# A change to a kernel

A Trainium2 kernel in raw Bass. Each change is traced through the code before it is run; then its result is given, and at the end why.

## The inputs

The reference program's inputs, by name, type and shape:

~~~text
x: float32 [16, 512, 128]
adj: float32 [512, 512]
L0_gnn_alpha_train: float32 [512]
L0_gnn_w: float32 [128, 128]
L0_gnn_d: float32 [128]
L0_gnn_fc_in_w: float32 [128, 128]
L0_gnn_fc_in_b: float32 [128]
L1_gnn_W_lin: float32 [128, 128]
L1_gnn_W_val: float32 [128, 128]
L1_gnn_a: float32 [4, 32]
L1_gnn_W_out: float32 [128, 128]
L1_gnn_src: int32 [256]
L1_gnn_dst: int32 [256]
~~~

## The kernel

This version passes the check below. Parts that the changes do not touch are left out, as marked.

~~~python
from contextlib import ExitStack
from math import comb
import concourse.bass as bass
from concourse import mybir
ALU = mybir.AluOpType
ACT = mybir.ActivationFunctionType
AX_X = mybir.AxisListType.X
F32 = mybir.dt.float32
F32R = mybir.dt.float32r
BF16 = mybir.dt.bfloat16
I32 = mybir.dt.int32
U32 = mybir.dt.uint32
P = 128
STEPS = 8
DT = 1.0 / STEPS
POW = 3
LN_EPS = 1e-5
LOG_EPS = 1e-8
SLOPE = 0.2
FAR = -1e30
LEAST = -3e38
def gnn_two_layers(nc, x, adj, alpha, w, d, fc_w, fc_b, W_lin, W_val, a, W_out, src, dst, out):
    B, N, D = x.shape
    E = src.shape[0]
    HEADS, DH = a.shape
    NT = N // P
    ET = E // P
    GB = 4
    NG = B // GB
    W = GB * D
    GH = GB * HEADS
    BLOCKS = (STEPS + POW) // POW
    assert D == P and N == NT * P and E == 2 * P and NT == 4 and BLOCKS == 3 and W == 512
    with ExitStack() as ctx:
        def sb(name, shape, dt=F32, where=ctx):
            return where.enter_context(nc.sbuf_tensor(name, shape, dt))
        def sem(name):
            return ctx.enter_context(nc.semaphore(name))
        X = sb("X", [P, NG, GB, NT, D])
        MT = [sb(f"MT{j}_{k}", [P, NT, N], F32R) for j in (1, 2, 3) for k in ("hi", "lo")]
        M1h, M1l, M2h, M2l, M3h, M3l = MT
        Zh = sb("Zh", [P, POW, BLOCKS * D], F32R)
        Zl = sb("Zl", [P, POW, BLOCKS * D], F32R)
        TB = sb("TB", [P, NT, D])
# ... lines 45 to 48 left out
        ident = sb("ident", [P, P])
# ... lines 50 to 57 left out
        lnw = sb("lnw", [P, 6, GB * NT])
        nodecol = sb("nodecol", [P, NT])
        scol_col = sb("scol_col", [P, NT])
        ccol = sb("ccol", [P, NT])
# ... lines 62 to 76 left out
        with ExitStack() as early:
            A = sb("A", [P, NT, N], F32, early)
            Mf = sb("Mf", [P, NT, NT, P], F32, early)
            Mh = sb("Mh", [P, NT, NT, P], F32R, early)
            Ml = sb("Ml", [P, NT, NT, P], F32R, early)
            stack = sb("stack", [P, STEPS + 1, 2 * D + 1], F32, early)
            wraw = sb("wraw", [P, 4, D], F32, early)
# ... lines 84 to 106 left out
        wT, wTd, R = feat[:, 0, :], feat[:, 1, :], feat[:, 2, :]
        zt = vv[:, :, :].rearrange("p b e -> p (b e)")
        urow = zt[0:POW, 0:N]
        nodegrid = lrt[:, :]
        egrid = lr[:, 0:E]
        idgrid = lr[:, E:E + P]
        small = lr[:, 3 * P:3 * P + 32]
# ... lines 114 to 123 left out
        picked = lr[:, 3 * P + 108:3 * P + 108 + ET]
        def ztk(k):
            return zt[:, k * D:(k + 1) * D] if k < STEPS else feat[:, 3, :]
        def ccols(i):
            return small[:, 22 + POW * i:22 + POW * (i + 1)]
        bank = [ctx.enter_context(nc.psum_tensor(f"bank{i}", [P, 512], F32)) for i in range(8)]
        PV, PZ, PA, PL = bank[0:2], bank[2:4], bank[4:6], bank[6:8]
        VB = PV + PA[1:2]
        names = """ld_adj ld_alpha ld_w ld_stack ld_cols ld_idx ld_l1 ld_a vv_free iota_done
            sig_done m_step m_done m_hi m_lo mt_mm mt_hi mt_lo z_step r_mm r_sb st_mm st_sb
            zt_done zt_mm zk_hi zk_lo ln1_step ln1_var ln1_std ln1_done w_mm3 w_hi w_lo id_done
            tb_step tb_mm u_sb bb_sb tb_hi tb_lo tb_out tb_added
            ed_step ed_mm ed_sb ed_flat ed_pick ed_picked ed_log ed_done lg_mm
            x0_c x0_t x0_hi x0_lo v_mm v_hi v_lo z_mm z_hi z_lo a1_mm a1_sum c_hi c_lo a2_mm a2_out
            ln2_step ln2_var ln2_std h_t h_hi h_lo g_mm g_hi g_lo u_mm u_t u_lr q_mm q_cp e_mm
            soft_step e_shift e_exp att_full att_hi attn_ready bc_mm av_f av_hi av_lo y_mm y_hi y_lo s_mm s_out stored
            """.split()
        S = type("Semaphores", (), {n: sem(n) for n in names})
        x_loaded = [sem(f"x_loaded{g}") for g in range(NG)]
        x_d = x.rearrange("(g b) (p t) d -> g p b t d", b=GB, t=NT)
        out_d = out.rearrange("(g b) (p t) d -> g p b t d", b=GB, t=NT)
        def xg(g, b=None, t=None):
            v = X[:, bass.ds(g, 1), :, :, :]
            if t is None:
                return v[:, :, b, :, :].rearrange("p o t d -> p (o t) d")
# ... lines 149 to 151 left out
        def ht(t):
            return (lrt if t % 2 else lr)[:, :]
        def gather_bank(b, last):
            return (PL + PV if last else PL + PL)[b][:, :]
# ... lines 156 to 159 left out
        def weighted(p):
            return (Gh[:, 0, :], Gl[:, 0, :]) if p else (
                avh[:, :, :].rearrange("p b e -> p (b e)"), avl[:, :, :].rearrange("p b e -> p (b e)"))
        def leaked(p, last):
            return B1[:, 0, :] if last and p else lr[:, :]
        def sloped(p, last):
            return B1[:, 1, :] if last and p else lrt[:, :]
        def project_banks(p, last):
            return PV if last and p else PL
        def part(t):
            return slice(t * P, (t + 1) * P)
        block = ctx.enter_context(nc.Block())
        @block.sync
        def _(sp):
            sp.dma_start(A[:, :, :], adj.rearrange("(p t) m -> p t m", t=NT)).then_inc(S.ld_adj, 16)
            for g in range(NG):
                if g == 1:
                    sp.wait_ge(S.ld_stack, 32)
                sp.dma_start(X[:, g, :, :, :], x_d[g]).then_inc(x_loaded[g], 16)
            for i, e in enumerate((src, dst)):
                sp.dma_start(irow[:, i, :], e.partition_broadcast(P)).then_inc(S.ld_idx, 16)
                sp.dma_start(icol[:, i, :], e.rearrange("(p t) -> p t", t=ET)).then_inc(S.ld_idx, 16)
            with sp.Fori(0, NG - 1) as g:
                sp.wait_ge(S.s_out, g * NT + NT)
                sp.dma_start(out_d[bass.ds(g, 1)].rearrange("o p b t d -> (o p) b t d"),
                             X[:, bass.ds(g, 1), :, :, :].rearrange("p o b t d -> p (o b) t d")).then_inc(S.stored, 16)
            for t in range(NT):
                sp.wait_ge(S.s_out, (NG - 1) * NT + t + 1)
                sp.dma_start(out_d[NG - 1][:, :, t, :], X[:, NG - 1, :, t, :]).then_inc(S.stored, 16)
            sp.wait_ge(S.stored, 16 * (NG - 1 + NT))
        @block.gpsimd
        def _(pool):
            exact = dict(allow_small_or_imprecise_dtypes=True)
            pool.iota(idgrid, [[1, P]], base=0, channel_multiplier=-1, **exact).then_inc(S.iota_done, 1)
            pool.iota(nodecol[:, :], [[1, NT]], base=0, channel_multiplier=NT, **exact).then_inc(S.iota_done, 1)
            pool.iota(nodegrid, [[1, NT], [NT, P]], base=0, channel_multiplier=0, **exact).then_inc(S.iota_done, 1)
            pool.iota(egrid, [[1, E]], base=0, channel_multiplier=0, **exact).then_inc(S.iota_done, 1)
            pool.iota(small[:, 8:8 + ET], [[1, ET]], base=0, channel_multiplier=ET, **exact).then_inc(S.iota_done, 1)
            pool.iota(small[:, 12:12 + HEADS], [[-DH, HEADS]], base=0, channel_multiplier=1, **exact).then_inc(S.iota_done, 1)
            pool.iota(sel.rearrange("p b (h e) -> p b h e", h=HEADS), [[HEADS, GB], [1, HEADS], [0, DH]],
                      base=0, channel_multiplier=-1, **exact).then_inc(S.iota_done, 1)
            pool.memset(apad[:, :, :], 0.0).then_inc(S.iota_done, 1)
            pool.wait_ge(S.ed_flat, 1)
            for t in range(ET):
                pool.indirect_dma_start(
                    picked[:, t:t + 1], None, adj.rearrange("n (m o) -> (n m) o", o=1),
                    bass.IndirectOffsetOnAxis(ap=flat[:, t:t + 1], axis=0)).then_inc(S.ed_picked, 16)
            def add_bias(g):
                for t in range(NT):
                    if t == 0:
                        pool.wait_ge(S.z_lo, g * (GB * NT) + GB * NT)
                    pool.tensor_tensor(xg(g, None, t), xg(g, None, t), TB[:, t:t + 1, :].to_broadcast([P, GB, D]),
                                       ALU.add).then_inc(S.tb_added, 1)
            def x0_norm(g, b):
                pool.wait_ge(S.x0_lo, g * GB + b)
                n = g * (GB * NT) + b * NT
                xb = xg(g, b)
                xo = xt[:, :].rearrange("p (t d) -> p t d", t=NT)
                pool.tensor_tensor(xo, xb, mean1[:, bass.ds(n, NT), None].to_broadcast([P, NT, D]), ALU.subtract).then_inc(S.x0_c, 1)
                pool.wait_ge(S.x0_c, n_made(g, b))
                pool.tensor_tensor(xo, xo, rstd1[:, bass.ds(n, NT), None].to_broadcast([P, NT, D]), ALU.mult).then_inc(S.x0_t, 1)
            def n_made(g, b):
                return g * GB + b - (GB + 1)
            def body(g, last):
                x0_norm(g, 2)
                x0_norm(g, 3)
                if not last:
                    x0_norm(g + 1, 0)
                add_bias(g)
                if not last:
                    x0_norm(g + 1, 1)
            pool.wait_ge(S.tb_out, 1)
            add_bias(0)
            with pool.Fori(1, NG - 1) as g:
                body(g, False)
            body(NG - 1, True)
        @block.tensor
        def _(pe):
            def product(o, ah, al, bh, bl, start, stop):
                pe.matmul(o, ah, bh, start=start, stop=False)
                pe.matmul(o, ah, bl, start=False, stop=False)
                return pe.matmul(o, al, bh, start=False, stop=stop)
            def setup_features():
                pe.wait_ge(S.id_done, 1)
                pe.wait_ge(S.ld_w, 16)
                pe.transpose(PZ[0][:, 0:P], wraw[:, 0, :], ident[:, :]).then_inc(S.r_mm, 1)
                pe.wait_ge(S.r_sb, 2)
                pe.matmul(PZ[0][:, P:2 * P], wTd, wT, start=True, stop=True).then_inc(S.r_mm, 1)
            def setup_power(i):
                if i == 1:
                    pe.wait_ge(S.ld_stack, 32)
                    pe.wait_ge(S.r_sb, 3)
                else:
                    pe.wait_ge(S.st_sb, i - 1)
                pe.matmul(PZ[1][:, 0:2 * D + 1], R, stack[:, i - 1, :], start=True, stop=True).then_inc(S.st_mm, 1)
            def setup_transposes():
                for c in range(NT):
                    if c == 0:
                        pe.wait_ge(S.m_done, NT)
                    for t in range(NT):
                        mm = pe.transpose((PV + PA)[c][:, part(t)], Mf[:, t, c, :], ident[:, :])
                    mm.then_inc(S.mt_mm, 1)
            def setup_square(j, inh, inl):
                pe.wait_ge(S.m_lo, 1)
                pe.wait_ge(S.mt_lo, NT * (j - 1))
                for c in range(NT):
                    if j == 2:
                        setup_power(2 * c + 2)
                        if c < NT - 1:
                            setup_power(2 * c + 3)
                    elif c == 1:
                        pe.wait_ge(S.v_lo, 2 * POW)
                    for t in range(NT):
                        mm = product((PA + PL)[c][:, :], Mh[:, t, c, :], Ml[:, t, c, :], inh[:, t, :], inl[:, t, :],
                                     t == 0, t == NT - 1)
                    mm.then_inc(S.mt_mm, 1)
            def setup_z():
                for k in range(STEPS + 1):
                    if k == 0:
                        pe.wait_ge(S.zt_done, 1)
                        pe.wait_ge(S.w_lo, 1)
                    if k >= 2:
                        pe.wait_ge(S.zk_lo, k - 1)
                    pe.transpose(PZ[k % 2][:, 0:P], ztk(k), ident[:, :]).then_inc(S.zt_mm, 1)
            def setup_weights():
                pe.wait_ge(S.ld_l1, 48)
                for i in range(3):
                    mm = pe.transpose(PZ[0][:, part(i)], wraw[:, 1 + i, :], ident[:, :])
                mm.then_inc(S.w_mm3, 1)
            def setup_bias_rows():
                pe.wait_ge(S.tb_step, 3)
                pe.wait_ge(S.w_lo, 1)
                pe.wait_ge(S.mt_lo, 2 * NT)
                n = 0
                for j, parts in enumerate(([onesr[:, :]], [M1h, M1l], [M2h, M2l])):
                    for m in parts:
                        for t in range(NT if j else 1):
                            rhs = m[:, t, :] if j else onesr[:, :]
                            mm = pe.matmul(PL[0][:, :], rowsel[:, j, :], rhs, start=(n == 0), stop=(n == 4 * NT))
                            n += 1
                mm.then_inc(S.tb_mm, 1)
                pe.wait_ge(S.mt_lo, 3 * NT)
                for i in range(BLOCKS):
                    mm = pe.transpose(PL[1][0:POW, part(i)], ccols(i), ident[:, :])
                mm.then_inc(S.tb_mm, 1)
            def setup_bias_blocks():
                pe.wait_ge(S.u_sb, 2)
                for t in range(NT):
                    if t >= 2:
                        pe.wait_ge(S.bb_sb, t - 1)
                    pe.matmul(PL[t % 2][:, 0:BLOCKS * D], urow[:, part(t)], crow[:, :], start=True, stop=True).then_inc(S.tb_mm, 1)
            def setup_bias_cube(r):
                if r == 0:
# ... lines 313 to 329 left out
            def setup_logs():
# ... lines 331 to 333 left out
                mm.then_inc(S.lg_mm, 1)
            def powers(g, b, j0=0, j1=POW):
                n = g * GB + b
                if j0 == 0:
                    pe.wait_ge(S.x0_lo, n + 1)
                xs = b % 2
                for j in range(j0, j1):
                    i = g * (GB * POW) + (b * POW + j)
                    o = VB[j]
                    if not (type(g) is int and g == 0 and b == 0):
                        pe.wait_ge(S.v_lo, i - 2)
                        if b == 0 and j == 2:
                            pe.wait_ge(S.a2_out, g * NT)
                    elif j == 2:
                        pe.wait_ge(S.mt_lo, 2 * NT)
                    for t in range(NT):
                        if j == 0:
                            pe.matmul(o[:, part(t)], x0h[:, xs, t, :], identr[:, :], start=True, stop=False)
                            mm = pe.matmul(o[:, part(t)], x0l[:, xs, t, :], identr[:, :], start=False, stop=True)
                        else:
                            mh, ml = (M1h, M1l) if j == 1 else (M2h, M2l)
                            mm = product(o[:, :], x0h[:, xs, t, :], x0l[:, xs, t, :], mh[:, t, :], ml[:, t, :],
                                         t == 0, t == NT - 1)
                    mm.then_inc(S.v_mm, 1)
            def blocks(g, b):
                for t in range(NT):
                    i = g * (GB * NT) + (b * NT + t)
                    if type(g) is int and g == 0 and b == 0 and t < 2:
                        pe.wait_ge(S.zk_lo, STEPS + 1)
                    else:
                        pe.wait_ge(S.z_lo, i - 1)
                    o = PZ[t % 2][:, 0:BLOCKS * D]
                    for j in range(POW):
                        if t == 0:
                            pe.wait_ge(S.v_lo, g * (GB * POW) + (b * POW + j + 1))
                        mm = product(o, Vh[:, b % 2, j, part(t)], Vl[:, b % 2, j, part(t)], Zh[:, j, :], Zl[:, j, :],
                                     j == 0, j == POW - 1)
                    mm.then_inc(S.z_mm, 1)
# ... lines 372 to 448 left out
                    pe.matmul(PL[t % 2][:, :], scat[:, r, part(t)], Gh[:, r, :], start=(r == 0), stop=False)
                    mm = pe.matmul(PL[t % 2][:, :], scat[:, r, part(t)], Gl[:, r, :], start=False, stop=(r == ET - 1))
                mm.then_inc(S.s_mm, 1)
            def first_body():
                powers(0, 0)
                powers(0, 1)
                setup_square(3, M2h, M2l)
                setup_z()
                blocks(0, 0)
                setup_bias_rows()
                powers(0, 2)
                setup_bias_blocks()
                blocks(0, 1)
                setup_bias_cube(0)
                powers(0, 3)
                setup_bias_cube(1)
                blocks(0, 2)
                setup_edges()
                blocks(0, 3)
                for stage in (1, 2):
                    for t in range(NT):
                        cube(0, t, stage)
                        if stage == 2 and t == 1:
                            setup_logs()
# ... lines 473 to 502 left out
                        scatter(l, t - 1)
                for t in range(0 if last else NT - 1, NT):
                    scatter(l, t)
            setup_features()
            setup_power(1)
            setup_transposes()
            setup_square(2, M1h, M1l)
            setup_weights()
            first_body()
            with pe.Fori(1, NG - 1) as g:
                body(g, False)
            body(NG - 1, True)
            l = NG - 1
# ... lines 516 to 528 left out
        def _(act):
            def copy(o, i):
                return act.activation(o, i, ACT.Copy)
            def x0_round(g, b):
                n = g * GB + b
                act.wait_ge(S.x0_t, n + 1)
                if not (type(g) is int and g == 0 and b < 2):
                    act.wait_ge(S.v_mm, n * POW - POW)
                act.activation(x0h[:, b % 2, :, :].rearrange("p t d -> p (t d)"), xt[:, :], ACT.Relu).then_inc(S.x0_hi, 1)
            def powers(g, b, j0=0, j1=POW):
                n = g * GB + b
                for j in range(j0, j1):
                    act.wait_ge(S.v_mm, g * (GB * POW) + (b * POW + j + 1))
                    if j == 0 and not (type(g) is int and g == 0 and b < 2):
                        act.wait_ge(S.z_mm, n * NT - NT)
                    copy(Vh[:, b % 2, j, :], VB[j][:, :]).then_inc(S.v_hi, 1)
            def blocks(g, b, t0=0, t1=NT):
                for t in range(t0, t1):
                    act.wait_ge(S.z_mm, g * (GB * NT) + (b * NT + t + 1))
                    if b == 0 and t == 0:
                        if type(g) is int and g == 0:
                            act.wait_ge(S.mt_mm, 3 * NT)
                            act.wait_ge(S.tb_step, 2)
                            act.wait_ge(S.zt_done, 1)
                        else:
                            act.wait_ge(S.c_lo, g * NT)
                            act.wait_ge(S.a1_mm, g * NT)
                    copy(B1[:, t, part(b)], PZ[t % 2][:, D:2 * D])
                    copy(B2h[:, t, part(b)], PZ[t % 2][:, 2 * D:3 * D]).then_inc(S.z_hi, 1)
# ... lines 558 to 562 left out
            def second_std(g):
                act.wait_ge(S.ln2_var, g + 1)
                act.activation(lnw[:, 4, :], lnw[:, 3, :], ACT.Sqrt).then_inc(S.ln2_std, 1)
# ... lines 566 to 575 left out
            def project(g, p, last=False):
# ... lines 577 to 579 left out
                act.wait_ge(S.q_mm, g * 2 + (p + 1))
                copy(vv[:, 2 * p:2 * p + 2, :].rearrange("p b e -> p (b e)"), qb[:, :]).then_inc(S.q_cp, 1)
            def exponent(g):
                act.wait_ge(S.e_shift, g + 1)
                act.activation(sm[2][:, :], sm[1][:, :], ACT.Exp).then_inc(S.e_exp, 1)
            def attention_round(g):
                act.wait_ge(S.att_full, g + 1)
                copy(atth[:, :], sm[1][:, :]).then_inc(S.att_hi, 1)
            def weigh(g, p, last=False):
                act.wait_ge(S.av_f, g * 2 + (p + 1))
                copy(weighted(p)[0],
                     vv[:, 2 * p:2 * p + 2, :].rearrange("p b e -> p (b e)")).then_inc(S.av_hi, 1)
            def edge_out(g, t):
                if t == 0:
                    act.wait_ge(S.y_mm, g * 2 + 2)
                copy(Gh[:, t, :], PL[t][:, :]).then_inc(S.y_hi, 1)
            def setup():
                act.dma_start(small[:, 0:NT], alpha.rearrange("(p t) -> p t", t=NT)).then_inc(S.ld_alpha, 16)
                act.dma_start(wraw[:, 0, :], w).then_inc(S.ld_w, 16)
                act.dma_start(small[:, 4:5], d.rearrange("(p o) -> p o", o=1)).then_inc(S.ld_cols, 16)
                act.dma_start(stack[:, 0, 0:D], fc_w).then_inc(S.ld_stack, 16)
                act.dma_start(stack[:, 0, 2 * D:2 * D + 1], fc_b.rearrange("(p o) -> p o", o=1)).then_inc(S.ld_stack, 16)
                act.dma_start(small[:, 5:6], a.rearrange("h (e o) -> (h e) o", o=1)).then_inc(S.ld_a, 16)
                for i, m in enumerate((W_lin, W_val, W_out)):
                    act.dma_start(wraw[:, 1 + i, :], m).then_inc(S.ld_l1, 16)
                act.wait_ge(S.ld_alpha, 16)
                act.activation(small[:, 16:16 + NT], small[:, 0:NT], ACT.Sigmoid).then_inc(S.sig_done, 1)
                for c in range(NT):
                    if c == 0:
                        stack_copy(1)
                    act.wait_ge(S.mt_mm, c + 1)
                    copy(M1h[:, c, :], (PV + PA)[c][:, :]).then_inc(S.mt_hi, 1)
                act.wait_ge(S.m_done, NT)
                copy(Mh[:, :, :, :].rearrange("p t c q -> p (t c q)"), Mf[:, :, :, :].rearrange("p t c q -> p (t c q)")).then_inc(S.m_hi, 1)
                stack_copy(2)
                stack_copy(3)
                act.wait_ge(S.ln1_var, 1)
                act.activation(lnw[:, 4, :], lnw[:, 3, :], ACT.Sqrt).then_inc(S.ln1_std, 1)
                for c in range(NT):
                    if c:
                        stack_copy(2 * c + 2)
                        if c < NT - 1:
                            stack_copy(2 * c + 3)
                    square_copy(2, c)
                    if c < 2:
                        x0_round(0, c)
                act.wait_ge(S.w_mm3, 1)
                for i, m3 in enumerate((linh, valh, outh)):
                    copy(m3[:, :], PZ[0][:, part(i)]).then_inc(S.w_hi, 1)
            def stack_copy(i):
                act.wait_ge(S.st_mm, i)
                copy(stack[:, i, :], PZ[1][:, 0:2 * D + 1]).then_inc(S.st_sb, 1)
            def square_copy(j, c):
                act.wait_ge(S.mt_mm, NT * (j - 1) + c + 1)
                copy((M2h if j == 2 else M3h)[:, c, :], (PA + PL)[c][:, :]).then_inc(S.mt_hi, 1)
            def first_std(g):
                act.wait_ge(S.ln1_var, g + 1)
                act.activation(lnw[:, 4, :], lnw[:, 3, :], ACT.Sqrt).then_inc(S.ln1_std, 1)
            def setup_z():
                for k in range(STEPS + 1):
                    act.wait_ge(S.zt_mm, k + 1)
                    copy(Zh[:, k % POW, part(k // POW)], PZ[k % 2][:, 0:P]).then_inc(S.zk_hi, 1)
            def setup_bias_rows():
                act.wait_ge(S.tb_mm, 1)
                copy(urow, PL[0][0:POW, :]).then_inc(S.u_sb, 1)
                act.wait_ge(S.tb_mm, 2)
                copy(crow[:, :], PL[1][0:POW, 0:BLOCKS * D]).then_inc(S.u_sb, 1)
            def setup_bias_blocks():
                for t in range(NT):
                    act.wait_ge(S.tb_mm, 3 + t)
                    copy(bb[:, t, :], PL[t % 2][:, 0:BLOCKS * D]).then_inc(S.bb_sb, 1)
                act.wait_ge(S.bb_sb, NT)
                copy(tbh[:, :, :], bb[:, :, 2 * D:3 * D]).then_inc(S.tb_hi, 1)
            def setup_bias_again():
                act.wait_ge(S.tb_step, 4)
                copy(tbh[:, :, :], TB[:, :, :]).then_inc(S.tb_hi, 1)
            def setup_logs():
                act.wait_ge(S.ed_log, 1)
                act.activation(picked[:, :], picked[:, :], ACT.Ln).then_inc(S.ed_pick, 1)
            def first_body():
                powers(0, 0)
                powers(0, 1)
                for c in range(NT):
                    square_copy(3, c)
                x0_round(0, 2)
                setup_z()
                for t in range(NT):
                    blocks(0, 0, t, t + 1)
                setup_bias_rows()
                first_std(1)
                powers(0, 2)
                x0_round(0, 3)
                setup_bias_blocks()
                blocks(0, 1)
                first_std(2)
                powers(0, 3, 0, 1)
                setup_bias_again()
                powers(0, 3, 1, 3)
                x0_round(1, 0)
                blocks(0, 2)
                first_std(3)
                blocks(0, 3)
                for t in range(NT):
                    middle(0, t)
                setup_logs()
                x0_round(1, 1)
                second_std(0)
# ... lines 687 to 747 left out
        def _(dve):
            def tt(o, x_, y_, op):
                return dve.tensor_tensor(o, x_, y_, op)
            def ts(o, x_, s1, s2, op0, op1=None):
                return dve.tensor_scalar(o, x_, s1, s2, op0, op1) if op1 is not None else dve.tensor_scalar(o, x_, s1, s2, op0)
            def stt(o, x_, s, y_, op0, op1):
                return dve.scalar_tensor_tensor(out=o, in0=x_, scalar=s, in1=y_, op0=op0, op1=op1)
            def low(o, v, hi):
                return tt(o, v, hi.bitcast(F32), ALU.subtract)
# ... lines 757 to 781 left out
            NORM_STEPS = 8
            def first_stats(g, b):
                if b == 0:
                    dve.wait_ge(x_loaded[g], 16)
                for t in range(NT):
                    mm = dve.bn_stats(stats[:, b * NT + t, :], X[:, g, b, t, :])
                if b == GB - 1:
                    mm.then_inc(S.ln1_done, 1)
            def first_mean(g):
                dve.wait_ge(S.ln1_done, g + 1)
                n = GB * NT
                norm_mean(g * NORM_STEPS, S.ln1_step, S.ln1_var, mean1[:, g * n:(g + 1) * n])
            def first_rstd(g):
                n = GB * NT
                norm_rstd(g, g * NORM_STEPS, S.ln1_step, S.ln1_std, rstd1[:, g * n:(g + 1) * n])
            def x0_norm(g, b):
                n = g * GB + b
                if not (type(g) is int and n == 0):
                    dve.wait_ge(S.x0_lo, n)
                for t in range(NT):
                    n = g * (GB * NT) + (b * NT + t)
                    mm = ts(xt[:, part(t)], xg(g, b, t), mean1[:, bass.ds(n, 1)], rstd1[:, bass.ds(n, 1)],
                            ALU.subtract, ALU.mult)
                mm.then_inc(S.x0_t, 1)
            def x0_low(g, b):
                dve.wait_ge(S.x0_hi, g * GB + (b + 1))
                stt(x0l[:, b % 2, :, :].rearrange("p t d -> p (t d)"), xt[:, :], 0.0,
                    x0h[:, b % 2, :, :].rearrange("p t d -> p (t d)").bitcast(F32), ALU.max, ALU.subtract).then_inc(S.x0_lo, 1)
            def powers(g, b, j0=0, j1=POW):
                for j in range(j0, j1):
                    dve.wait_ge(S.v_hi, g * (GB * POW) + (b * POW + j + 1))
                    low(Vl[:, b % 2, j, :], VB[j][:, :], Vh[:, b % 2, j, :]).then_inc(S.v_lo, 1)
            def blocks(g, b, t0=0, t1=NT):
                for t in range(t0, t1):
                    dve.wait_ge(S.z_hi, g * (GB * NT) + (b * NT + t + 1))
                    tt(xg(g, b, t), PZ[t % 2][:, 0:D], xg(g, b, t), ALU.add)
                    low(B2l[:, t, part(b)], PZ[t % 2][:, 2 * D:3 * D], B2h[:, t, part(b)]).then_inc(S.z_lo, 1)
# ... lines 819 to 837 left out
            def second_rstd(g):
                norm_rstd(g, g * L2 + NT, S.ln2_step, S.ln2_std, norm2[:, 1, :])
# ... lines 840 to 857 left out
            SOFT = 7
            def scan(o, mask, v, first, op0, op1):
                return dve.tensor_tensor_scan(o, mask, v, first, op0, op1)
# ... lines 861 to 883 left out
            def attention_low(g):
                dve.wait_ge(S.att_hi, g + 1)
                low(attl[:, :], sm[1][:, :], atth[:, :]).then_inc(S.attn_ready, 1)
            def weigh(g, p):
                dve.wait_ge(S.bc_mm, g * 2 + (p + 1))
                v = vv[:, 2 * p:2 * p + 2, :].rearrange("p b e -> p (b e)")
                tt(v, PZ[p][:, :], v, ALU.mult).then_inc(S.av_f, 1)
            def weigh_low(g, p, last=False):
                dve.wait_ge(S.av_hi, g * 2 + (p + 1))
                hi_, lo_ = weighted(p)
                low(lo_, vv[:, 2 * p:2 * p + 2, :].rearrange("p b e -> p (b e)"), hi_).then_inc(S.av_lo, 1)
            def edge_out(g, t):
                dve.wait_ge(S.y_hi, g * ET + (t + 1))
                low(Gl[:, t, :], PL[t][:, :], Gh[:, t, :]).then_inc(S.y_lo, 1)
            def second_layer(g, t):
                dve.wait_ge(S.s_mm, g * NT + (t + 1))
                tt(xg(g, None, t), PL[t % 2][:, :].rearrange("p (b d) -> p b d", b=GB), xg(g, None, t), ALU.add).then_inc(S.s_out, 1)
            def setup():
                dve.wait_ge(S.iota_done, 1)
                ts(ident[:, :], idgrid, 0.0, None, ALU.is_equal).then_inc(S.id_done, 1)
                ts(stack[:, 0, D:2 * D], idgrid, 0.0, None, ALU.is_equal).then_inc(S.r_sb, 1)
                ts(identr[:, :], idgrid, 0.0, None, ALU.is_equal)
                dve.wait_ge(S.sig_done, 1)
                ts(scol_col[:, :], small[:, 16:16 + NT], DT / 2, None, ALU.mult)
                ts(ccol[:, :], small[:, 16:16 + NT], -DT / 2, 1.0 - DT, ALU.mult, ALU.add).then_inc(S.m_step, 1)
                dve.wait_ge(S.ld_cols, 16)
                ts(small[:, 20:21], small[:, 4:5], 0.0, 1.0, ALU.max, ALU.min).then_inc(S.z_step, 1)
                dve.wait_ge(S.r_mm, 1)
                dve.wait_ge(S.z_step, 1)
                ts(wTd, PZ[0][:, 0:P], small[:, 20:21], DT, ALU.mult, ALU.mult)
                dve.tensor_copy(wT, PZ[0][:, 0:P]).then_inc(S.r_sb, 1)
                dve.wait_ge(S.iota_done, 3)
                dve.wait_ge(S.m_step, 1)
                dve.wait_ge(S.ld_adj, 16)
                for t in range(NT):
                    m = Mf[:, t, :, :].rearrange("p c q -> p (c q)")
                    ts(m, nodegrid, nodecol[:, t:t + 1], ccol[:, t:t + 1], ALU.is_equal, ALU.mult).then_inc(S.m_step, 1)
                for t in range(NT):
                    dve.wait_ge(S.m_step, 2 + t)
                    stt(Mf[:, t, :, :], A[:, t, :].rearrange("p (q c) -> p c q", c=NT), scol_col[:, t:t + 1],
                        Mf[:, t, :, :], ALU.mult, ALU.add).then_inc(S.m_done, 1)
                dve.wait_ge(S.r_mm, 2)
                dve.tensor_copy(R, PZ[0][:, P:2 * P]).then_inc(S.r_sb, 1)
                for c in range(NT):
                    dve.wait_ge(S.mt_hi, c + 1)
                    low(M1l[:, c, :], (PV + PA)[c][:, :], M1h[:, c, :]).then_inc(S.mt_lo, 1)
                dve.wait_ge(S.m_hi, 1)
                low(Ml[:, :, :, :].rearrange("p t c q -> p (t c q)"), Mf[:, :, :, :].rearrange("p t c q -> p (t c q)"),
                    Mh[:, :, :, :].rearrange("p t c q -> p (t c q)")).then_inc(S.m_lo, 1)
                dve.wait_ge(S.iota_done, 8)
                ts(selr[:, :, :], sel, 0.0, None, ALU.is_equal).then_inc(S.vv_free, 1)
                for b in range(GB):
                    first_stats(0, b)
                first_mean(0)
                first_rstd(0)
                for c in range(NT):
                    if c < 2:
                        x0_norm(0, c)
                    square_low(2, c)
                    if c < 2:
                        x0_low(0, c)
                dve.wait_ge(S.w_hi, 3)
                for i, (lo_, hi_) in enumerate(((linl, linh), (vall, valh), (outl, outh))):
                    mm = low(lo_[:, :], PZ[0][:, part(i)], hi_[:, :])
                mm.then_inc(S.w_lo, 1)
            def square_low(j, c):
                dve.wait_ge(S.mt_hi, (j - 1) * NT + c + 1)
                lo_, hi_ = (M2l, M2h) if j == 2 else (M3l, M3h)
                low(lo_[:, c, :], (PA + PL)[c][:, :], hi_[:, c, :]).then_inc(S.mt_lo, 1)
            def setup_zt(i):
                if i < 0:
                    dve.wait_ge(S.st_sb, STEPS)
                    dve.wait_ge(S.vv_free, 1)
                    for k in range(STEPS + 1):
                        last = ts(ztk(k), stack[:, STEPS - k, 0:D], float(comb(STEPS, k)), None, ALU.mult)
                else:
                    dve.wait_ge(S.z_step, i + 2)
                    for k in range(STEPS - i):
                        last = stt(ztk(k), stack[:, i, D:2 * D], DT * comb(i + k, k), ztk(k), ALU.mult, ALU.add)
                last.then_inc(S.z_step if i < STEPS - 1 else S.zt_done, 1)
            def setup_ccols():
                for k in range(STEPS + 1):
                    mm = ts(ccols(k // POW)[:, k % POW:k % POW + 1], stack[:, STEPS - k, 2 * D:2 * D + 1],
                            float(comb(STEPS, k)), None, ALU.mult)
                mm.then_inc(S.tb_step, 1)
            def setup_z():
                for k in range(STEPS + 1):
                    dve.wait_ge(S.zk_hi, k + 1)
                    low(Zl[:, k % POW, part(k // POW)], PZ[k % 2][:, 0:P], Zh[:, k % POW, part(k // POW)]).then_inc(S.zk_lo, 1)
            def setup_ones():
                dve.wait_ge(S.tb_step, 1)
                dve.memset(onesr[:, :].bitcast(F32), 1.0)
                for j in range(POW):
                    mm = dve.memset(rowsel[:, j, :].bitcast(F32), 0.0)
                mm.then_inc(S.tb_step, 1)
                for j in range(POW):
                    if j == 0:
                        dve.wait_ge(S.tb_step, 2)
                    mm = dve.memset(rowsel[:, j, j:j + 1].bitcast(F32), 1.0 if j else 1.0 / P)
                mm.then_inc(S.tb_step, 1)
            def setup_bias_first():
                dve.wait_ge(S.tb_hi, 1)
                low(tbl[:, :, :], bb[:, :, 2 * D:3 * D], tbh[:, :, :]).then_inc(S.tb_lo, 1)
            def setup_bias_again():
                dve.wait_ge(S.tb_mm, 3 + NT)
                tt(TB[:, :, :], PL[0][:, :].rearrange("p (t d) -> p t d", t=NT), bb[:, :, D:2 * D], ALU.add).then_inc(S.tb_step, 1)
                dve.wait_ge(S.tb_hi, 2)
                low(tbl[:, :, :], TB[:, :, :], tbh[:, :, :]).then_inc(S.tb_lo, 1)
            def setup_bias_last():
                dve.wait_ge(S.tb_mm, 4 + NT)
                tt(TB[:, :, :], PL[1][:, :].rearrange("p (t d) -> p t d", t=NT), bb[:, :, 0:D], ALU.add).then_inc(S.tb_out, 1)
            def setup_edges_rank(step):
                if step == 0:
                    dve.wait_ge(S.ld_idx, 64)
                    dve.tensor_copy(rowf[:, :], irow[:, 0, :])
                    dve.tensor_copy(colf, icol.rearrange("p s t -> p t s")).then_inc(S.ed_step, 1)
# ... lines 1000 to 1058 left out
            def setup_logs_out():
                dve.wait_ge(S.lg_mm, 1)
                dve.tensor_copy(lgrow[:, :], PL[0][0:GH, 0:E]).then_inc(S.ed_done, 1)
            def first_body():
                setup_zt(-1)
# ... lines 1064 to 1076 left out
                setup_ccols()
                powers(0, 1, 2, 3)
                square_low(3, 0)
                square_low(3, 1)
                x0_norm(0, 2)
                square_low(3, 2)
                square_low(3, 3)
                x0_low(0, 2)
                setup_z()
                setup_ones()
                for t in range(NT):
                    blocks(0, 0, t, t + 1)
                    first_stats(1, t)
                first_mean(1)
                powers(0, 2, 0, 1)
                first_rstd(1)
# ... lines 1093 to 1250 left out
def kernel(x, adj, L0_gnn_alpha_train, L0_gnn_w, L0_gnn_d, L0_gnn_fc_in_w, L0_gnn_fc_in_b,
# ... lines 1252 to 1260 left out
    for name, value in given.items():
        v = np.ascontiguousarray(value)
        arrays[f"in_{name}"] = v
        args.append(nc.dram_tensor(f"in_{name}", v.shape, mybir.dt.from_np(v.dtype), kind="ExternalInput").ap())
    out = nc.dram_tensor("out", arrays["in_x"].shape, F32, kind="ExternalOutput").ap()
# ... lines 1266 to 1268 left out
~~~

## The check

Each version is built for the chip and then run in the instruction-level simulator with its race detector on. The run must end, and the outputs must be finite and agree with the reference within bounds. A version can fail by a data race, a semaphore race, a deadlock, NaN or inf, wrong values, a read of memory that it has not written, or a refusal by the build. The simulator fills memory that was never written with NaN and refuses most reads of bytes that still belong to an earlier tile.

## Change 1, to the kernel above

~~~diff
--- before.py
+++ after.py
@@ -129,8 +129,8 @@
         bank = [ctx.enter_context(nc.psum_tensor(f"bank{i}", [P, 512], F32)) for i in range(8)]
         PV, PZ, PA, PL = bank[0:2], bank[2:4], bank[4:6], bank[6:8]
         VB = PV + PA[1:2]
-        names = """ld_adj ld_alpha ld_w ld_stack ld_cols ld_idx ld_l1 ld_a vv_free iota_done
-            sig_done m_step m_done m_hi m_lo mt_mm mt_hi mt_lo z_step r_mm r_sb st_mm st_sb
+        names = """ld_alpha ld_w ld_stack ld_cols ld_idx ld_l1 ld_a vv_free iota_done
+            sig_done m_step m_done m_hi m_lo_first m_lo_rest mt_mm mt_hi mt_lo z_step r_mm r_sb st_mm st_sb
             zt_done zt_mm zk_hi zk_lo ln1_step ln1_var ln1_std ln1_done w_mm3 w_hi w_lo id_done
             tb_step tb_mm u_sb bb_sb tb_hi tb_lo tb_out tb_added
             ed_step ed_mm ed_sb ed_flat ed_pick ed_picked ed_log ed_done lg_mm
@@ -139,6 +139,7 @@
             soft_step e_shift e_exp att_full att_hi attn_ready bc_mm av_f av_hi av_lo y_mm y_hi y_lo s_mm s_out stored
             """.split()
         S = type("Semaphores", (), {n: sem(n) for n in names})
+        ld_adj = [sem(f"ld_adj{h}") for h in range(2)]
         x_loaded = [sem(f"x_loaded{g}") for g in range(NG)]
         x_d = x.rearrange("(g b) (p t) d -> g p b t d", b=GB, t=NT)
         out_d = out.rearrange("(g b) (p t) d -> g p b t d", b=GB, t=NT)
@@ -171,10 +172,14 @@
         block = ctx.enter_context(nc.Block())
         @block.sync
         def _(sp):
-            sp.dma_start(A[:, :, :], adj.rearrange("(p t) m -> p t m", t=NT)).then_inc(S.ld_adj, 16)
-            for g in range(NG):
-                if g == 1:
-                    sp.wait_ge(S.ld_stack, 32)
+            for t in range(0, NT, 2):
+                sp.dma_start(A[:, t:t + 2, :], adj.rearrange("(p t) m -> p t m", t=NT)[:, t:t + 2, :]).then_inc(ld_adj[t // 2], 16)
+            sp.wait_ge(S.ld_alpha, 16)
+            sp.dma_start(X[:, 0, :, :, :], x_d[0]).then_inc(x_loaded[0], 16)
+            for i, m in enumerate((W_lin, W_val, W_out)):
+                sp.dma_start(wraw[:, 1 + i, :], m).then_inc(S.ld_l1, 16)
+            sp.dma_start(small[:, 5:6], a.rearrange("h (e o) -> (h e) o", o=1)).then_inc(S.ld_a, 16)
+            for g in range(1, NG):
                 sp.dma_start(X[:, g, :, :, :], x_d[g]).then_inc(x_loaded[g], 16)
             for i, e in enumerate((src, dst)):
                 sp.dma_start(irow[:, i, :], e.partition_broadcast(P)).then_inc(S.ld_idx, 16)
@@ -199,6 +204,9 @@
             pool.iota(sel.rearrange("p b (h e) -> p b h e", h=HEADS), [[HEADS, GB], [1, HEADS], [0, DH]],
                       base=0, channel_multiplier=-1, **exact).then_inc(S.iota_done, 1)
             pool.memset(apad[:, :, :], 0.0).then_inc(S.iota_done, 1)
+            for t in range(2):
+                pool.wait_ge(S.m_hi, t + 1)
+                pool.tensor_tensor(Ml[:, t, :, :], Mf[:, t, :, :], Mh[:, t, :, :].bitcast(F32), ALU.subtract).then_inc(S.m_lo_first, 1)
             pool.wait_ge(S.ed_flat, 1)
             for t in range(ET):
                 pool.indirect_dma_start(
@@ -253,34 +261,35 @@
                     pe.wait_ge(S.st_sb, i - 1)
                 pe.matmul(PZ[1][:, 0:2 * D + 1], R, stack[:, i - 1, :], start=True, stop=True).then_inc(S.st_mm, 1)
             def setup_transposes():
-                for c in range(NT):
-                    if c == 0:
-                        pe.wait_ge(S.m_done, NT)
-                    for t in range(NT):
+                for t in range(NT):
+                    pe.wait_ge(S.m_done, t + 1)
+                    for c in range(NT):
                         mm = pe.transpose((PV + PA)[c][:, part(t)], Mf[:, t, c, :], ident[:, :])
-                    mm.then_inc(S.mt_mm, 1)
-            def setup_square(j, inh, inl):
-                pe.wait_ge(S.m_lo, 1)
-                pe.wait_ge(S.mt_lo, NT * (j - 1))
-                for c in range(NT):
-                    if j == 2:
-                        setup_power(2 * c + 2)
-                        if c < NT - 1:
-                            setup_power(2 * c + 3)
-                    elif c == 1:
+                        if t == NT - 1:
+                            mm.then_inc(S.mt_mm, 1)
+            def setup_square(j, c0, c1):
+                inh, inl = (M1h, M1l) if j == 2 else (M2h, M2l)
+                for c in range(c0, c1):
+                    if j == 3 and c == 3:
                         pe.wait_ge(S.v_lo, 2 * POW)
                     for t in range(NT):
-                        mm = product((PA + PL)[c][:, :], Mh[:, t, c, :], Ml[:, t, c, :], inh[:, t, :], inl[:, t, :],
+                        if j == 2 and t % 2 == 0 and 2 <= 2 * c + t // 2 + 1 <= STEPS:
+                            setup_power(2 * c + t // 2 + 1)
+                        if c == 0:
+                            if j == 2:
+                                pe.wait_ge(S.m_lo_rest if t // 2 else S.m_lo_first, t % 2 + 1)
+                            pe.wait_ge(S.mt_lo, NT * (j - 2) + t + 1)
+                        mm = product((PL + PA)[c][:, :], Mh[:, t, c, :], Ml[:, t, c, :], inh[:, t, :], inl[:, t, :],
                                      t == 0, t == NT - 1)
                     mm.then_inc(S.mt_mm, 1)
             def setup_z():
-                for k in range(STEPS + 1):
-                    if k == 0:
+                for i in range(BLOCKS):
+                    if i == 0:
                         pe.wait_ge(S.zt_done, 1)
                         pe.wait_ge(S.w_lo, 1)
-                    if k >= 2:
-                        pe.wait_ge(S.zk_lo, k - 1)
-                    pe.transpose(PZ[k % 2][:, 0:P], ztk(k), ident[:, :]).then_inc(S.zt_mm, 1)
+                    for j in range(POW):
+                        mm = pe.transpose((PZ + PV)[i][:, part(j)], ztk(POW * i + j), ident[:, :])
+                    mm.then_inc(S.zt_mm, 1)
             def setup_weights():
                 pe.wait_ge(S.ld_l1, 48)
                 for i in range(3):
@@ -359,7 +368,7 @@
                 for t in range(NT):
                     i = g * (GB * NT) + (b * NT + t)
                     if type(g) is int and g == 0 and b == 0 and t < 2:
-                        pe.wait_ge(S.zk_lo, STEPS + 1)
+                        pe.wait_ge(S.zk_lo, BLOCKS)
                     else:
                         pe.wait_ge(S.z_lo, i - 1)
                     o = PZ[t % 2][:, 0:BLOCKS * D]
@@ -452,8 +461,9 @@
             def first_body():
                 powers(0, 0)
                 powers(0, 1)
-                setup_square(3, M2h, M2l)
+                setup_square(3, 0, NT - 1)
                 setup_z()
+                setup_square(3, NT - 1, NT)
                 blocks(0, 0)
                 setup_bias_rows()
                 powers(0, 2)
@@ -506,7 +516,7 @@
             setup_features()
             setup_power(1)
             setup_transposes()
-            setup_square(2, M1h, M1l)
+            setup_square(2, 0, NT)
             setup_weights()
             first_body()
             with pe.Fori(1, NG - 1) as g:
@@ -599,30 +609,30 @@
                 act.dma_start(small[:, 4:5], d.rearrange("(p o) -> p o", o=1)).then_inc(S.ld_cols, 16)
                 act.dma_start(stack[:, 0, 0:D], fc_w).then_inc(S.ld_stack, 16)
                 act.dma_start(stack[:, 0, 2 * D:2 * D + 1], fc_b.rearrange("(p o) -> p o", o=1)).then_inc(S.ld_stack, 16)
-                act.dma_start(small[:, 5:6], a.rearrange("h (e o) -> (h e) o", o=1)).then_inc(S.ld_a, 16)
-                for i, m in enumerate((W_lin, W_val, W_out)):
-                    act.dma_start(wraw[:, 1 + i, :], m).then_inc(S.ld_l1, 16)
                 act.wait_ge(S.ld_alpha, 16)
                 act.activation(small[:, 16:16 + NT], small[:, 0:NT], ACT.Sigmoid).then_inc(S.sig_done, 1)
+                for t in range(NT):
+                    act.wait_ge(S.m_done, t + 1)
+                    copy(Mh[:, t, :, :], Mf[:, t, :, :]).then_inc(S.m_hi, 1)
                 for c in range(NT):
+                    act.wait_ge(S.mt_mm, c + 1)
+                    copy(M1h[:, c, :], (PV + PA)[c][:, :]).then_inc(S.mt_hi, 1)
                     if c == 0:
                         stack_copy(1)
-                    act.wait_ge(S.mt_mm, c + 1)
-                    copy(M1h[:, c, :], (PV + PA)[c][:, :]).then_inc(S.mt_hi, 1)
-                act.wait_ge(S.m_done, NT)
-                copy(Mh[:, :, :, :].rearrange("p t c q -> p (t c q)"), Mf[:, :, :, :].rearrange("p t c q -> p (t c q)")).then_inc(S.m_hi, 1)
                 stack_copy(2)
+                square_copy(2, 0)
                 stack_copy(3)
-                act.wait_ge(S.ln1_var, 1)
-                act.activation(lnw[:, 4, :], lnw[:, 3, :], ACT.Sqrt).then_inc(S.ln1_std, 1)
-                for c in range(NT):
-                    if c:
-                        stack_copy(2 * c + 2)
-                        if c < NT - 1:
-                            stack_copy(2 * c + 3)
-                    square_copy(2, c)
-                    if c < 2:
-                        x0_round(0, c)
+                stack_copy(4)
+                first_std(0)
+                square_copy(2, 1)
+                stack_copy(5)
+                stack_copy(6)
+                square_copy(2, 2)
+                x0_round(0, 0)
+                stack_copy(7)
+                stack_copy(8)
+                square_copy(2, 3)
+                x0_round(0, 1)
                 act.wait_ge(S.w_mm3, 1)
                 for i, m3 in enumerate((linh, valh, outh)):
                     copy(m3[:, :], PZ[0][:, part(i)]).then_inc(S.w_hi, 1)
@@ -631,14 +641,14 @@
                 copy(stack[:, i, :], PZ[1][:, 0:2 * D + 1]).then_inc(S.st_sb, 1)
             def square_copy(j, c):
                 act.wait_ge(S.mt_mm, NT * (j - 1) + c + 1)
-                copy((M2h if j == 2 else M3h)[:, c, :], (PA + PL)[c][:, :]).then_inc(S.mt_hi, 1)
+                copy((M2h if j == 2 else M3h)[:, c, :], (PL + PA)[c][:, :]).then_inc(S.mt_hi, 1)
             def first_std(g):
                 act.wait_ge(S.ln1_var, g + 1)
                 act.activation(lnw[:, 4, :], lnw[:, 3, :], ACT.Sqrt).then_inc(S.ln1_std, 1)
             def setup_z():
-                for k in range(STEPS + 1):
-                    act.wait_ge(S.zt_mm, k + 1)
-                    copy(Zh[:, k % POW, part(k // POW)], PZ[k % 2][:, 0:P]).then_inc(S.zk_hi, 1)
+                for i in range(BLOCKS):
+                    act.wait_ge(S.zt_mm, i + 1)
+                    copy(Zh[:, :, part(i)], (PZ + PV)[i][:, 0:POW * D].rearrange("p (j d) -> p j d", j=POW)).then_inc(S.zk_hi, 1)
             def setup_bias_rows():
                 act.wait_ge(S.tb_mm, 1)
                 copy(urow, PL[0][0:POW, :]).then_inc(S.u_sb, 1)
@@ -659,10 +669,11 @@
             def first_body():
                 powers(0, 0)
                 powers(0, 1)
-                for c in range(NT):
+                for c in range(NT - 1):
                     square_copy(3, c)
                 x0_round(0, 2)
                 setup_z()
+                square_copy(3, NT - 1)
                 for t in range(NT):
                     blocks(0, 0, t, t + 1)
                 setup_bias_rows()
@@ -906,42 +917,47 @@
                 dve.wait_ge(S.sig_done, 1)
                 ts(scol_col[:, :], small[:, 16:16 + NT], DT / 2, None, ALU.mult)
                 ts(ccol[:, :], small[:, 16:16 + NT], -DT / 2, 1.0 - DT, ALU.mult, ALU.add).then_inc(S.m_step, 1)
-                dve.wait_ge(S.ld_cols, 16)
-                ts(small[:, 20:21], small[:, 4:5], 0.0, 1.0, ALU.max, ALU.min).then_inc(S.z_step, 1)
-                dve.wait_ge(S.r_mm, 1)
-                dve.wait_ge(S.z_step, 1)
-                ts(wTd, PZ[0][:, 0:P], small[:, 20:21], DT, ALU.mult, ALU.mult)
-                dve.tensor_copy(wT, PZ[0][:, 0:P]).then_inc(S.r_sb, 1)
-                dve.wait_ge(S.iota_done, 3)
-                dve.wait_ge(S.m_step, 1)
-                dve.wait_ge(S.ld_adj, 16)
-                for t in range(NT):
-                    m = Mf[:, t, :, :].rearrange("p c q -> p (c q)")
-                    ts(m, nodegrid, nodecol[:, t:t + 1], ccol[:, t:t + 1], ALU.is_equal, ALU.mult).then_inc(S.m_step, 1)
-                for t in range(NT):
-                    dve.wait_ge(S.m_step, 2 + t)
-                    stt(Mf[:, t, :, :], A[:, t, :].rearrange("p (q c) -> p c q", c=NT), scol_col[:, t:t + 1],
-                        Mf[:, t, :, :], ALU.mult, ALU.add).then_inc(S.m_done, 1)
+                for t in range(NT):
+                    if t == 2:
+                        dve.wait_ge(S.r_mm, 1)
+                        dve.wait_ge(S.z_step, 1)
+                        ts(wTd, PZ[0][:, 0:P], small[:, 20:21], DT, ALU.mult, ALU.mult)
+                        dve.tensor_copy(wT, PZ[0][:, 0:P]).then_inc(S.r_sb, 1)
+                    if t == 0:
+                        dve.wait_ge(S.m_step, 1)
+                    dve.wait_ge(ld_adj[t // 2], 16)
+                    ts(Mf[:, t, :, :], A[:, t, :].rearrange("p (q c) -> p c q", c=NT), scol_col[:, t:t + 1], None, ALU.mult).then_inc(S.m_step, 1)
+                    if t == 0:
+                        dve.wait_ge(S.ld_cols, 16)
+                        ts(small[:, 20:21], small[:, 4:5], 0.0, 1.0, ALU.max, ALU.min).then_inc(S.z_step, 1)
+                    if t % 2:
+                        for u in (t - 1, t):
+                            dve.wait_ge(S.m_step, 2 + u)
+                            stt(Mf[:, u, u, :], ident[:, :], ccol[:, u:u + 1], Mf[:, u, u, :], ALU.mult, ALU.add).then_inc(S.m_done, 1)
                 dve.wait_ge(S.r_mm, 2)
                 dve.tensor_copy(R, PZ[0][:, P:2 * P]).then_inc(S.r_sb, 1)
                 for c in range(NT):
+                    if c < 2:
+                        dve.wait_ge(S.m_hi, 3 + c)
+                        low(Ml[:, 2 + c, :, :], Mf[:, 2 + c, :, :], Mh[:, 2 + c, :, :]).then_inc(S.m_lo_rest, 1)
                     dve.wait_ge(S.mt_hi, c + 1)
                     low(M1l[:, c, :], (PV + PA)[c][:, :], M1h[:, c, :]).then_inc(S.mt_lo, 1)
-                dve.wait_ge(S.m_hi, 1)
-                low(Ml[:, :, :, :].rearrange("p t c q -> p (t c q)"), Mf[:, :, :, :].rearrange("p t c q -> p (t c q)"),
-                    Mh[:, :, :, :].rearrange("p t c q -> p (t c q)")).then_inc(S.m_lo, 1)
                 dve.wait_ge(S.iota_done, 8)
                 ts(selr[:, :, :], sel, 0.0, None, ALU.is_equal).then_inc(S.vv_free, 1)
-                for b in range(GB):
-                    first_stats(0, b)
+                first_stats(0, 0)
+                first_stats(0, 1)
+                square_low(2, 0)
+                first_stats(0, 2)
+                first_stats(0, 3)
                 first_mean(0)
                 first_rstd(0)
-                for c in range(NT):
-                    if c < 2:
-                        x0_norm(0, c)
-                    square_low(2, c)
-                    if c < 2:
-                        x0_low(0, c)
+                square_low(2, 1)
+                x0_norm(0, 0)
+                square_low(2, 2)
+                x0_low(0, 0)
+                x0_norm(0, 1)
+                square_low(2, 3)
+                x0_low(0, 1)
                 dve.wait_ge(S.w_hi, 3)
                 for i, (lo_, hi_) in enumerate(((linl, linh), (vall, valh), (outl, outh))):
                     mm = low(lo_[:, :], PZ[0][:, part(i)], hi_[:, :])
@@ -949,7 +965,7 @@
             def square_low(j, c):
                 dve.wait_ge(S.mt_hi, (j - 1) * NT + c + 1)
                 lo_, hi_ = (M2l, M2h) if j == 2 else (M3l, M3h)
-                low(lo_[:, c, :], (PA + PL)[c][:, :], hi_[:, c, :]).then_inc(S.mt_lo, 1)
+                low(lo_[:, c, :], (PL + PA)[c][:, :], hi_[:, c, :]).then_inc(S.mt_lo, 1)
             def setup_zt(i):
                 if i < 0:
                     dve.wait_ge(S.st_sb, STEPS)
@@ -967,9 +983,9 @@
                             float(comb(STEPS, k)), None, ALU.mult)
                 mm.then_inc(S.tb_step, 1)
             def setup_z():
-                for k in range(STEPS + 1):
-                    dve.wait_ge(S.zk_hi, k + 1)
-                    low(Zl[:, k % POW, part(k // POW)], PZ[k % 2][:, 0:P], Zh[:, k % POW, part(k // POW)]).then_inc(S.zk_lo, 1)
+                for i in range(BLOCKS):
+                    dve.wait_ge(S.zk_hi, i + 1)
+                    low(Zl[:, :, part(i)], (PZ + PV)[i][:, 0:POW * D].rearrange("p (j d) -> p j d", j=POW), Zh[:, :, part(i)]).then_inc(S.zk_lo, 1)
             def setup_ones():
                 dve.wait_ge(S.tb_step, 1)
                 dve.memset(onesr[:, :].bitcast(F32), 1.0)
@@ -1080,9 +1096,9 @@
                 square_low(3, 1)
                 x0_norm(0, 2)
                 square_low(3, 2)
-                square_low(3, 3)
                 x0_low(0, 2)
                 setup_z()
+                square_low(3, 3)
                 setup_ones()
                 for t in range(NT):
                     blocks(0, 0, t, t + 1)
~~~

### Trace

1. Hunks in order.
- Names: `ld_adj` leaves `S` and becomes a list of two; `m_lo` becomes `m_lo_first` and `m_lo_rest`.
- SP: adj arrives in two DMAs; SP waits for `ld_alpha`; the W matrices and `a` load from SP; the `ld_stack` wait is gone.
- Pool: two `tensor_tensor` instructions write `Ml[:, 0:2]`.
- PE: transposes run t-outer; `setup_square` takes c0 and c1, uses `(PL + PA)[c]`, and has powers woven in; `setup_z` makes three groups in PZ0, PZ1, PV0; `blocks` waits `zk_lo` for 3; column 3 of square 3 follows `setup_z`.
- ACT: `Mh` in four pieces, new copy order, new banks, `setup_z` in three.
- DVE: `Mf` is built by scaling A and adding ident on the diagonal, `Ml[:, 2:4]`, new order of stats, norms and lows.

2. Is the new `Mf` the same matrix? The old grid holds c + 4q and `nodecol` holds 4p + t, so equality means c = t and q = p. The new `stt(Mf[:, u, u, :], ident[:, :], ccol[:, u:u + 1], ...)` adds ccol exactly there. `m_step` is 1 after ccol and 2 + t after each scaling. At t=1 the waits are 2 and 3; at t=3 they are 4 and 5. Each covers its own scaling. ident and scol_col come from earlier DVE instructions than the one giving `m_step` 1. The increment of a later instruction on that in-order queue, as the Trainium skill's PSUM page describes it (strict FIFO), covers them. The removed `iota_done` 3 wait guarded nodegrid and nodecol, which this block no longer reads; the wait for 8 stays.

3. Are the loads covered? A[:, 0:2] raises `ld_adj[0]` and A[:, 2:4] raises `ld_adj[1]`; t // 2 selects the right one, and 16 on a private semaphore is full completion. `ld_l1` still totals 48, all waited together. `ld_alpha` is issued by ACT with no wait before it, so SP gets past its wait. The dropped `ld_stack` wait gated only the X[1] issue; PE keeps its own wait for 32.

4. Who writes Ml? Pool waits `m_hi` 1 and 2, then writes t=0 and 1. DVE waits `m_hi` 3 and 4 and writes t=2 and 3. Operands are all SBUF, so Pool may touch them, and the high part is bitcast to F32 as `low` does. PE at c=0 waits first≥1, first≥2, rest≥1, rest≥2, each followed by `mt_lo` t + 1. One engine's compute instructions increment each semaphore, in order, so no wait can be met by the wrong producer. Pool is released by ACT, which needs only `m_done`.

5. Could DVE overwrite Mf or Mh space while Pool still reads it? `x0_norm(0, 0)` follows `square_low(2, 1)`, waiting `mt_hi` 6, which needs `mt_mm` 6, issued after PE passed `m_lo_first` 2. That closes xt. Placement of selr and stats is in lines left out.

6. Transposes: PE waits `m_done` 1 to 4 and fills part t of four banks; only t=3 increments, in c order, giving `mt_mm` 1 to 4. ACT reading PV0 at 1 finds all four parts done, since matmuls complete in order. PE next writes other banks.

7. Powers in square 2: 2c + t // 2 + 1 gives 1 (skipped) and 2 at c=0, 3 and 4 at c=1, 5 and 6 at c=2, 7 and 8 at c=3. ACT takes stack 1 after M1h[0], then 2, square 0, 3, 4, std, square 1, 5, 6, square 2, round 0, 7, 8, square 3, round 1. Does it lock? `first_std(0)` needs DVE's stats and `square_low(2, 0)`, whose `mt_hi` 5 ACT already gave. Round 0 needs `x0_norm(0, 0)`, after `mt_hi` 6, already given. `x0_low(0, 0)` follows `square_low(2, 2)`, with `mt_hi` 7 given before round 0. Round 1 needs `x0_norm(0, 1)`, after `x0_lo` 1. No cycle. Power i waits `st_sb` i - 1 before rewriting PZ1, and the open accumulation group is in another bank.

8. Square banks. Square 2 uses PL0, PL1, PA0, PA1; PA held transposes, whose low reads end at `mt_lo` 4, waited at c=0. `powers(0, 0)` writes PA1 at j=2 after `mt_lo` 8, so square 2's last bank is free. Square 3 at c=0 waits `mt_lo` 5 before using PL0, and `mt_lo` 5 to 8 before using PL1 and PA0. At c=3 it uses PA1 and waits `v_lo` 6, the last read of `powers(0, 1)`. The guard moved with the bank.

9. PV0 in `setup_z` is the suspicious access. `powers(0, 1)` j=0 wrote PV0, and its low read is `v_lo` 4. PE there waited only 1, 2 and 3, and the wait for 6 now comes after `setup_z`. Does another wait cover 4? PE waits `zt_done` 1, given by `setup_zt(7)` on DVE. The printed lines show `setup_zt(-1)`, a gap at 1064 to 1076, then `setup_ccols()` and `powers(0, 1, 2, 3)`. So calls covering the five earlier low steps and `setup_zt` 0 to 7 lie in the gap. If the j=0 low precedes `setup_zt(7)`, DVE order closes it. Thirteen lines would fit five powers and eight zt calls one by one, but their order is not printed. This stays a residual risk, with no shown failure.

10. The other `setup_z` banks: PZ0 was last read before `w_lo`, which is waited. PZ1 was last read by stack copy 8, and DVE waits `st_sb` 8 before zt. k = 3i + j lands at Zh[:, j, part(i)], the old k % 3 and k // 3. Three parts are 384 columns, within 512. `zk_lo` reaches 3, which `blocks(0, 0)` awaits before PZ is rewritten and before `powers(0, 2)` rewrites PV0.

11. After square 3: `setup_bias_rows` writes PL0, which now held column 0. Its `mt_lo` 8 wait alone is too weak, but `tb_step` 3 comes from `setup_ones`, after `square_low(3, 3)` on DVE. PL1 waits `mt_lo` 12. `powers(0, 2)` j=2 writes PA1 with only `v_lo` 6 of its own, while column 3 sits there; PE already passed `mt_lo` 12 in the bias rows. ACT's first B1 write still waits `mt_mm` 12, after the last Mh and Ml read.

12. Order around column 3: PE does columns 0 to 2, z, then column 3; ACT copies 0 to 2, round 2, z, 3; DVE lows 0, 1, norm, 2, x0_low, z, 3. Counts are `mt_mm` 9, 10, 11, then 12, all matching. Zh and Zl, written earlier than before, are allocated outside `early`.

13. Weighing: every printed chain closes. The riskiest access is the `setup_z` transpose into PV0, closed by `pe.wait_ge(S.zt_done, 1)` provided the hidden DVE order is the natural one; otherwise a data race would come first. The forecast is a pass.

Verdict before the run: it passes the check (chance of passing: 85 in 100).

### Result

The version passed the check.

## Why change 1 passed

A near version failed with a semaphore race:

~~~text
SemaphoreRace: DVE (I-2967) waits for semaphore $100 ld_adj >= 16, which can be met by SP (I-52) (incremented it to 16) and also by SP (I-53) (incremented it to 32): on hardware the wait may pass after either.
~~~

From that version to this one (the hunks that bear on the fault; 7 others are left out):

~~~diff
--- before.py
+++ after.py
@@ -130,5 +130,5 @@
         PV, PZ, PA, PL = bank[0:2], bank[2:4], bank[4:6], bank[6:8]
         VB = PV + PA[1:2]
-        names = """ld_adj ld_alpha ld_w ld_stack ld_cols ld_idx ld_l1 ld_a vv_free iota_done
+        names = """ld_alpha ld_w ld_stack ld_cols ld_idx ld_l1 ld_a vv_free iota_done
             sig_done m_step m_done m_hi m_lo_first m_lo_rest mt_mm mt_hi mt_lo z_step r_mm r_sb st_mm st_sb
             zt_done zt_mm zk_hi zk_lo ln1_step ln1_var ln1_std ln1_done w_mm3 w_hi w_lo id_done
@@ -140,4 +140,5 @@
             """.split()
         S = type("Semaphores", (), {n: sem(n) for n in names})
+        ld_adj = [sem(f"ld_adj{h}") for h in range(2)]
         x_loaded = [sem(f"x_loaded{g}") for g in range(NG)]
         x_d = x.rearrange("(g b) (p t) d -> g p b t d", b=GB, t=NT)
@@ -173,5 +174,5 @@
         def _(sp):
             for t in range(0, NT, 2):
-                sp.dma_start(A[:, t:t + 2, :], adj.rearrange("(p t) m -> p t m", t=NT)[:, t:t + 2, :]).then_inc(S.ld_adj, 16)
+                sp.dma_start(A[:, t:t + 2, :], adj.rearrange("(p t) m -> p t m", t=NT)[:, t:t + 2, :]).then_inc(ld_adj[t // 2], 16)
             sp.wait_ge(S.ld_alpha, 16)
             sp.dma_start(X[:, 0, :, :, :], x_d[0]).then_inc(x_loaded[0], 16)
@@ -924,5 +926,5 @@
                     if t == 0:
                         dve.wait_ge(S.m_step, 1)
-                    dve.wait_ge(S.ld_adj, 16 * (t // 2 + 1))
+                    dve.wait_ge(ld_adj[t // 2], 16)
                     ts(Mf[:, t, :, :], A[:, t, :].rearrange("p (q c) -> p c q", c=NT), scol_col[:, t:t + 1], None, ALU.mult).then_inc(S.m_step, 1)
                     if t == 0:
~~~

The riskiest edit splits the adj load into two DMAs that may be in flight together. Each half now has its own semaphore: SP raises `ld_adj[t // 2]` after filling `A[:, t:t + 2, :]`, and DVE runs `dve.wait_ge(ld_adj[t // 2], 16)` before scaling `A[:, t, :]`. So 16 can only mean that this half has landed.

The near version let both DMAs raise `S.ld_adj` and waited for `16 * (t // 2 + 1)`. The message names that wait at 16 and both producers, I-52 and I-53. The deciding rule is in the message (different increments can meet one wait) and in the Trainium skill's DMA page: up to 16 SDMA engines add their increments separately, so a second transfer's early increments can fill the first one's count, and each in-flight slot needs its own semaphore. On a chip DVE could then scale rows of A that had not arrived; that was not run.

The bank swap holds too. Column 3 of square 3 uses PA1 after `pe.wait_ge(S.v_lo, 2 * POW)`, which covers the last read of `powers(0, 1)`. The `setup_z` transposes into PV0 sit behind `pe.wait_ge(S.zt_done, 1)`; that this covers the fourth `v_lo` depends on DVE lines left out, and the simulator reported no race there.

The trace in hindsight. The forecast was right. Step 3 decided the point that the near version got wrong: "16 on a private semaphore is full completion". One clause of step 3 is too narrow: the dropped `ld_stack` wait did not gate only the X[1] issue, because SP issues in order and the wait also held back every SP DMA behind it. The conclusion stands, since PE keeps its own wait for 32. Recounted: `m_step` waits 2, 3, 4, 5; powers 2 to 8 inside square 2; `mt_lo` 5 to 8 before square 3 uses its inputs; `v_lo` 6 before PA1; `zk_lo` 3. Step 9 rested on left-out DVE lines and a guess at their order; the clean run settles that no race was reported on PV0 in the simulator. Step 5 left the placement of selr and stats open; the run reported no fault there either. Step 3 named the semaphore guard in a single line, and step 13 ranked PV0 above it.

To carry over. When one load is split into several DMAs so that a consumer can start on the first part, check that each part in flight has its own semaphore, because a wait for the first 16 on a shared one can be met by the other part's increments.
